# A change to a kernel

A Trainium2 kernel in raw Bass. Each change is traced through the code before it is run; then its result is given, and at the end why.

## The inputs

From the reference program:

~~~python
kernel_name = 'mk_lm_tower_d1_tok_ids256_r4_71a524'
~~~

The reference program's inputs, by name, type and shape:

~~~text
x: int32 [32, 512]
mask_BS_i0_1: int32 [32, 512]
itok_BS_0_299: int32 [32, 512]
L0_tok_skill_w: float32 [21]
L0_tok_skill_b: float32 [21]
L0_tok_att_w: float32 [21]
L0_tok_att_b: float32 [21]
L0_tok_mast_w: float32 [22]
L0_tok_mast_b: float32 [22]
L0_tok_proj_w: float32 [64, 64]
L0_tok_proj_b: float32 [64]
L0_attn_E: float32 [64, 256]
L0_attn_Dx: float32 [256, 64]
L0_attn_Dy: float32 [256, 64]
L0_ffn_gamma: float32 [64]
L0_ffn_beta: float32 [64]
L0_ffn_Wr: float32 [64, 8]
L0_ffn_br: float32 [8]
L0_ffn_W1: float32 [8, 64, 128]
L0_ffn_b1: float32 [8, 128]
L0_ffn_W2: float32 [8, 128, 64]
L0_ffn_b2: float32 [8, 64]
~~~

## The kernel

This version passes the check below. Parts that the changes do not touch are left out, as marked.

~~~python
from contextlib import ExitStack
import numpy as np
import concourse.bass as bass
from concourse import mybir
F32 = mybir.dt.float32
F16 = mybir.dt.float16
BF16 = mybir.dt.bfloat16
I32 = mybir.dt.int32
U32 = mybir.dt.uint32
ALU = mybir.AluOpType
ACT = mybir.ActivationFunctionType
AX_X = mybir.AxisListType.X
P = 128
B, S = 32, 512
C = S // P
J = B * C
D = 64
NS = 256
NK = NS // P
E = 8
HID = 128
NP = E // 2
# ... lines 23 to 25 left out
PIECES = 3
KF = NF * PIECES * PIECES
DECAY = 0.97
EPS = 1e-5
L1_EPS = 1e-12
RSQRT_SEED = float(0x5F3759DF)
OFF = [0, 512, 896, 1152]
WIDE = [S - P * sc for sc in range(C)]
CAUSAL = OFF[-1] + WIDE[-1]
GROUP = 8
NG = J // GROUP
# ... lines 37 to 40 left out
    def __init__(self, eng, sem, base=0):
        self.eng, self.sem, self.base, self.n = eng, sem, base, 0
# ... lines 43 to 45 left out
    def last(self):
        self.eng.wait_ge(self.sem, self.base + self.n)
def wait(eng, sem, value):
    if not isinstance(value, int) or value > 0:
        eng.wait_ge(sem, value)
def program(nc, x, r, skill_w, skill_b, att_w, att_b, mast_w, mast_b, proj_w, proj_b, Ea, Dx, Dy, gamma, beta,
            Wr, br, W1, b1, W2, b2, ident, masks, decays, out):
    with ExitStack() as ctx:
        def sb(name, shape, dt=F32):
            return ctx.enter_context(nc.sbuf_tensor(name, shape, dt))
        def sem(name):
            return ctx.enter_context(nc.semaphore(name))
        def scratch(name, shape, dt):
# ... lines 59 to 65 stand in the diff
        xi, ri = sb("xi", [J, P], I32), sb("ri", [J, P], I32)
        xf, rf = sb("xf", [J, P]), sb("rf", [J, P])
        ident_f, mask_sb = sb("ident_f", [P, P]), sb("mask_sb", [P, 2 * P])
        causal_f = mask_sb[:, P:2 * P]
        ident_h, ident_b = sb("ident_h", [P, P], F16), sb("ident_b", [P, P], BF16)
        upto_b = sb("upto_b", [P, P], BF16)
        dec = sb("dec", [P, 2 * C + E])
        fold_f = sb("fold_f", [P, D])
        skill_T, right_T = sb("skill_T", [P, J]), sb("right_T", [P, J])
        skill_row = sb("skill_row", [J, P], BF16)
        right_parts = sb("right_parts", [P, J, 4], BF16)
# ... lines 77 to 79 left out
        table = sb("table", [NF, D + NS])
        table_c, table_cT = sb("table_c", [NF, D]), sb("table_cT", [D, NF])
        table_m = sb("table_m", [NF, 1])
        table_p = sb("table_p", [NF, PIECES, D + NS], BF16)
# ... lines 84 to 90 stand in the diff
        bet_wide = sb("bet_wide", [D, P])
        w1_sb, w1g = sb("w1_sb", [D, E, HID]), sb("w1g", [D, E, HID])
        w1T = sb("w1T", [HID, E, D])
        w1_scale, w1_inv = sb("w1_scale", [HID, E]), sb("w1_inv", [HID, E])
        w1_p = sb("w1_p", [HID, 2, E, 2, D], F16)
        w1k = sb("w1k", [P, 2, E, HID], F16)
        b1_sb, b1T = sb("b1_sb", [E, HID]), sb("b1T", [HID, E])
        w2_sb = sb("w2_sb", [HID, E, D])
        b2_sb, b2_pair = sb("b2_sb", [NP, P]), sb("b2_pair", [P, NP])
        wr_sb, wr_g, wr_r = sb("wr_sb", [P, E]), sb("wr_g", [P, E]), sb("wr_r", [P, E])
        wr_p = sb("wr_p", [P, PIECES, E], BF16)
        br_sb = sb("br_sb", [P, E])
        attempts = sb("attempts", [P, J])
        valid, feat_t = sb("valid", [P, J]), sb("feat_t", [P, J])
        feat = sb("feat", [P, NF, J])
        feat_r = sb("feat_r", [P, NF, J])
        stat_h0 = sb("stat_h0", [P, J, 6])
        mean_h0, var_h0 = sb("mean_h0", [P, J]), sb("var_h0", [P, J])
# ... lines 109 to 115 stand in the diff
        feat_k = sb("feat_k", [P, J * P], BF16)
        same = sb("same", [P, 2, C * (S + P)], BF16)
        def over(array, at, *shape):
# ... lines 119 to 126 stand in the diff
        factor = over(same_flat, 0, 2, S)
        xs = over(parts_flat, 2 * S, NK, S)
        pm = over(parts_flat, 9 * S, CAUSAL)
        ub, ub_t = over(same_flat, 2 * S, C, D), over(same_flat, 2 * S + C * D, C, D)
        aT, a_sq, ones_d = sb("aT", [P, 2 * P]), sb("a_sq", [P, 2 * P]), sb("ones_d", [P, 2, 2])
        ys = over(parts_flat, 4 * S, NK, S)
# ... lines 133 to 139 left out
        x_p, xT = sb("x_p", [P, C, 2 * D], F16), [sb("xT_even", [P, S], F16), sb("xT_odd", [P, S], F16)]
# ... lines 141 to 144 left out
        wb = [over(skill_rows[:], E * S, NP, S), over(parts_flat, 12 * S, NP, S)]
        hid = over(skill_rows[:], 0, E, S)
        tm = over(skill_rows[:], (E + NP) * S, NP, S)
        half, acc = over(parts_flat, 6 * S, 2, S), over(parts_flat, 8 * S, S)
        o_sb = sb("o_sb", [P, C, D])
# ... lines 150 to 158 stand in the diff
        ids_ready, gammas_in, wide_beta = sem("ids_ready"), sem("gammas_in"), sem("wide_beta")
        pe_tok_T, pe_wT, pe_bias = sem("pe_tok_T"), sem("pe_wT"), sem("pe_bias")
        projT_in, pe_tab, tab_c_in, pe_tabT, tabT_in, pe_g, table_ready = (
# ... lines 162 to 175 stand in the diff
        pe_xT, pe_lg, pe_hid, pe_zz, pe_wT2, pe_fold = (
            sem("pe_xT"), sem("pe_lg"), sem("pe_hid"), sem("pe_zz"), sem("pe_wT2"), sem("pe_fold"))
        ac_off, ac_aT, ac_sq, ac_xh, ac_xT = sem("ac_off"), sem("ac_aT"), sem("ac_sq"), sem("ac_xh"), sem("ac_xT")
        ac_gelu, ac_tanh, ac_wT = sem("ac_gelu"), sem("ac_tanh"), sem("ac_wT")
# ... lines 180 to 199 left out
        def wide(ap, n):
            return ap.unsqueeze(2).to_broadcast([ap.shape[0], ap.shape[1], n])
# ... lines 202 to 208 left out
        def _(sp):
            sp.dma_start(xi[:], x.rearrange("b (c p) -> (b c) p", p=P)).then_inc(ld_x, 16)
            sp.dma_start(ri[:], r.rearrange("b (c p) -> (b c) p", p=P)).then_inc(ld_x, 16)
            sp.dma_start(ident_f[:], ident).then_inc(ld_c, 16)
            sp.dma_start(mask_sb[:], masks).then_inc(ld_c, 16)
            sp.dma_start(dec[:], decays).then_inc(ld_c, 16)
            sp.dma_start(proj_sb[:], proj_w).then_inc(ld_w, 16)
            sp.dma_start(projb[:], proj_b.unsqueeze(0)).then_inc(ld_w, 16)
            sp.wait_ge(zeroed, 1)
            sp.dma_start(s4[0:D3, 0:1], skill_w.unsqueeze(1)).then_inc(ld_w, 16)
            sp.dma_start(s4[D3:2 * D3, 1:2], att_w.unsqueeze(1)).then_inc(ld_w, 16)
            sp.dma_start(s4[2 * D3:D, 2:3], mast_w.unsqueeze(1)).then_inc(ld_w, 16)
            sp.dma_start(s4[0:D3, 3:4], skill_b.unsqueeze(1)).then_inc(ld_w, 16)
            sp.dma_start(s4[D3:2 * D3, 3:4], att_b.unsqueeze(1)).then_inc(ld_w, 16)
            sp.dma_start(s4[2 * D3:D, 3:4], mast_b.unsqueeze(1)).then_inc(ld_w, 16)
            sp.dma_start(dx_sb[:], Dx.rearrange("(k p) d -> p k d", p=P)).then_inc(ld_w, 16)
            sp.wait_ge(rows_ready, 1)
            sp.dma_start(skill_row_d, skill_row[:]).then_inc(st_rows, 16)
            sp.wait_ge(st_rows, 16)
            rows = skill_row_d.rearrange("j p -> (j p)").unsqueeze(0)
            n = J * P // 4
            for q in range(4):
                sp.dma_start(skill_rows[:, q * n:(q + 1) * n],
                             rows[:, q * n:(q + 1) * n].to_broadcast([P, n])).then_inc(ld_rows[q], 16)
            sp.wait_ge(table_ready, 1)
            sp.dma_start(table_d, table_p[:]).then_inc(st_table, 16)
            sp.wait_ge(st_table, 16)
            sp.wait_ge(table_zeroed, 1)
            for g in range(PIECES):
# ... lines 238 to 251 stand in the diff
                wait(sp, dv_x, 2 * b)
                row = factor_d[bass.ds(b, 1)].rearrange("o two t -> o (two t)")
                sp.dma_start(factor.rearrange("p two t -> p (two t)"), row.to_broadcast([P, 2 * S]))\
                  .then_inc(ld_factor, 16)
            def store(b):
                sp.wait_ge(dv_out, b + 1)
                sp.dma_start(out[bass.ds(b, 1)].rearrange("o (c p) d -> p (o c) d", p=P), o_sb[:]).then_inc(st_out, 16)
            def spread(b, side):
# ... lines 260 to 262 left out
                for n in range(2):
                    rows = w_d[side:side + 1].rearrange("o (q two) t -> o two q t", two=2)[:, n]
                    sp.dma_start(wb[side][n * D:(n + 1) * D], rows.to_broadcast([D, NP, S])).then_inc(ld_wb, 16)
            def turn(i, att, rt, done, ahead, side):
                if ahead:
                    load_factor(i + 1)
                if rt:
# ... lines 270 to 276 stand in the diff
            turn(3, True, True, False, True, 1)
            with sp.Fori(0, B // 2 - 3) as two:
                turn(2 * two + 4, True, True, True, True, 0)
                turn(2 * two + 5, True, True, True, True, 1)
# ... lines 281 to 286 left out
            sp.wait_ge(st_out, 16 * B)
        @block.gpsimd
        def _(pool):
            pool.memset(s4[:], 0.0).then_inc(zeroed, 1)
            pool.dma_start(gam2[0:D, :], gamma.unsqueeze(1)).then_inc(ld_w3, 16)
            pool.dma_start(gam2[D:P, :], gamma.unsqueeze(1)).then_inc(ld_w3, 16)
            pool.dma_start(bet[:], beta.unsqueeze(1)).then_inc(ld_w3, 16)
            pool.dma_start(wr_sb[0:D, :], Wr).then_inc(ld_w3, 16)
            pool.dma_start(wr_sb[D:P, :], Wr).then_inc(ld_w3, 16)
            pool.dma_start(br_sb[:], br.unsqueeze(0).to_broadcast([P, E])).then_inc(ld_w3, 16)
# ... lines 297 to 302 stand in the diff
                    pool.wait_ge(h0_in, NG)
                wait(pool, po_ub, b)
                pool.tensor_tensor(ub_t[:], h_of(b), wide(mean_h0[:, bass.ds(b * C, C)], D), ALU.subtract)\
                    .then_inc(po_in, 1)
            def weighted_input(b):
                wait(pool, pe_a, b)
                pool.wait_ge(po_in, b + 1)
                pool.tensor_tensor(ub[:], ub_t[:], wide(u_scale[:, bass.ds(b * C, C)], D), ALU.mult).then_inc(po_ub, 1)
            def z_scale(b):
                pool.wait_ge(dv_var_z, b + 1)
                pool.tensor_tensor(t_z[:, 3, :], t_z[:, 2, :], power[:], ALU.pow).then_inc(po_z_scale, 1)
            def centred(b):
                pool.wait_ge(dv_h, b + 1)
                wait(pool, po_xc, b)
                pool.tensor_tensor(h_scale[:], t_h[:, 2, :], power[:], ALU.pow).then_inc(po_h_scale, 1)
                pool.tensor_tensor(xc_t[:], h_of(b), wide(h_mean[:], D), ALU.subtract).then_inc(po_xt, 1)
# ... lines 319 to 321 left out
                pool.tensor_tensor(xc[:], xc_t[:], wide(h_scale[:], D), ALU.mult).then_inc(po_xc, 1)
            def centred_low(b):
                pool.wait_ge(ac_xh, b + 1)
                pool.tensor_tensor(x_p[:, :, D:2 * D], xc[:], x_p[:, :, 0:D], ALU.subtract).then_inc(po_xl, 1)
            def add_pairs(b, n):
                pool.wait_ge(dv_tm, NP * b + 2 * n + 2)
                wait(pool, po_acc, b)
                pool.tensor_tensor(half[:, n, :], tm[:, 2 * n, :], tm[:, 2 * n + 1, :], ALU.add).then_inc(po_half, 1)
            def add_halves(b):
                pool.wait_ge(po_half, 2 * b + 2)
                wait(pool, pe_fold, b)
                pool.tensor_tensor(acc[:], half[:, 0, :], half[:, 1, :], ALU.add).then_inc(po_acc, 1)
            def turn(i, att, res, rt, mlp, done, ahead, side):
# ... lines 335 to 343 left out
                    centred_input(i + 1)
                if res:
                    centred_low(i - 1)
                if ahead:
# ... lines 348 to 353 stand in the diff
            turn(1, True, True, False, False, False, True, 1)
            turn(2, True, True, True, False, False, True, 0)
            turn(3, True, True, True, True, False, True, 1)
            with pool.Fori(0, B // 2 - 3) as two:
                turn(2 * two + 4, True, True, True, True, True, True, 0)
                turn(2 * two + 5, True, True, True, True, True, True, 1)
# ... lines 360 to 364 left out
            add_pairs(B - 1, 1)
            add_halves(B - 1)
        @block.scalar
# ... lines 368 to 374 stand in the diff
            act.wait_ge(ld_c, 48)
            act.activation(tanh_g[:], dec[:, 0:C], ACT.Gelu)
            zeros = feat_parts[:].rearrange("p j n -> p (j n)").bitcast(F32).rearrange("p (a b) -> p a b", b=P)
            act.activation(zeros, ident_f[:].unsqueeze(1).to_broadcast([P, J // 2, P]), ACT.Copy, scale=0.0)\
               .then_inc(parts_zeroed, 1)
            def group(g, side):
                act.wait_ge(pe_h0, g + 1)
                act.activation(h_all[:, bass.ds(g * GROUP * D, GROUP * D)], h0_bank[side][:, :], ACT.Copy)\
                   .then_inc(h0_in, 1)
                for n in range(GROUP // 2 - 1):
                    act.wait_ge(pe_g2, (GROUP // 2) * g + n + 1)
                    for k in range(2):
                        pre = bank[2 + n][:, k * NS:(k + 1) * NS]
                        act.activation(pre, pre, ACT.Relu,
                                       accum_out=upd_sum[:, bass.ds(g * GROUP + 2 * n + k, 1)]).then_inc(sum_a, 1)
# ... lines 390 to 395 stand in the diff
                act.activation(pm[:, OFF[sc] + P:OFF[sc] + WIDE[sc]], n_bank[sc % 2][:, P:WIDE[sc]], ACT.Copy)\
                   .then_inc(ac_off, 1)
            def attn_T(b):
                act.wait_ge(pe_a, b + 1)
                wait(act, pe_y, NK * b)
                act.activation(aT[:], az[:, 0:2 * P], ACT.Copy).then_inc(ac_aT, 1)
# ... lines 402 to 404 left out
            def centred_high(b):
                act.wait_ge(po_xc, b + 1)
                wait(act, pe_xT, b)
                act.activation(x_p[:, :, 0:D], xc[:], ACT.Copy).then_inc(ac_xh, 1)
            def centred_T(b, side):
                act.wait_ge(pe_xT, b + 1)
                wait(act, pe_hid, E * (b - 1))
                act.activation(xT[side][:], ly_x, ACT.Copy).then_inc(ac_xT, 1)
            def gelu(b, e):
                if isinstance(b, int) and b + e == 0:
                    act.wait_ge(weights_in, 1)
                act.wait_ge(pe_hid, E * b + e + 1)
                wait(act, pe_zz, NP * (b - 1) + e // 2 + 1)
                act.activation(hid[:, e, :], h_bank[e % 2][:, :], ACT.Gelu, bias=b1T[:, e:e + 1],
                               scale=w1_scale[:, e:e + 1]).then_inc(ac_gelu, 1)
# ... lines 420 to 422 left out
            def weights_T(b):
                act.wait_ge(pe_wT2, b + 1)
                wait(act, st_w, 16 * b)
                wait(act, dv_tm, NP * (b - 1))
                act.activation(wT[:], ly_w[0:C * E, :], ACT.Copy).then_inc(ac_wT, 1)
            def z_copy(b):
                act.wait_ge(pe_z, b + 1)
                wait(act, dv_h, b)
                act.activation(zv_sb[:], az_zv, ACT.Copy).then_inc(ac_z, 1)
# ... lines 432 to 479 left out
        def _(dve):
            s = Steps(dve, dve_set)
            def op(instruction):
                s.done(instruction)
                s.last()
            def rsqrt(y, v, t, chain):
                chain.done(dve.tensor_scalar(y.bitcast(I32), v.bitcast(I32), -0.5, RSQRT_SEED, ALU.mult, ALU.add))
                for _ in range(3):
                    chain.last()
                    chain.done(dve.tensor_tensor(t, y, y, ALU.mult))
                    chain.last()
                    chain.done(dve.scalar_tensor_tensor(t, t, -0.5, v, ALU.mult, ALU.mult))
                    chain.last()
                    chain.done(dve.scalar_tensor_tensor(y, t, 1.5, y, ALU.add, ALU.mult))
# ... lines 494 to 510 left out
            dve.tensor_copy(ident_h[:], ident_f[:]).then_inc(ids_ready, 1)
            dve.tensor_copy(ident_b[:], ident_f[:]).then_inc(ids_ready, 1)
# ... lines 513 to 525 left out
            dve.tensor_tensor(right_parts[:, :, 3], feat_t[:], right_parts[:, :, 2], ALU.subtract).then_inc(tok_in, 1)
# ... lines 527 to 533 left out
            dve.tensor_scalar(table_c[:], table[:, 0:D], table_m[:, 0:1], None, ALU.subtract).then_inc(tab_c_in, 1)
# ... lines 535 to 543 left out
            def equal(b, side):
# ... lines 545 to 551 left out
                dve.tensor_tensor(own, own, upto_b[:].unsqueeze(1).to_broadcast([P, C, P]), ALU.mult)\
                   .then_inc(same_in, 1)
# ... lines 554 to 586 left out
            dve.nop().then_inc(feats_in, 1)
# ... lines 588 to 591 left out
            def group(g, side):
# ... lines 593 to 596 left out
                dve.wait_ge(pe_g2, (GROUP // 2) * (g + 1))
                for k in range(2):
                    at = g * GROUP + GROUP - 2 + k
                    pre = bank[5][:, k * NS:(k + 1) * NS]
                    dve.tensor_scalar(pre, pre, 0.0, None, ALU.max, ALU.add,
                                      accum_out=upd_sum[:, bass.ds(at, 1)]).then_inc(sum_v, 1)
                dve.wait_ge(h0_bn, GROUP * (g + 1))
                dve.tensor_copy(stat_h0[:, bass.ds(g * GROUP, GROUP), :], stat_g[:, side]).then_inc(h0_stats, 1)
# ... lines 605 to 609 left out
            with dve.Fori(1, NG // 2 - 1) as pair:
# ... lines 611 to 614 left out
            features(NG - 1, 1)
            group(NG - 2, 0)
            group(NG - 1, 1)
            dve.wait_ge(h0_stats, NG)
            dve.wait_ge(sum_v, 2 * NG)
            dve.wait_ge(sum_a, (GROUP - 2) * NG)
            mean(stat_h0, mean_h0[:], feat_t[:], s)
# ... lines 622 to 692 stand in the diff
                    dve.wait_ge(pe_pre, NK * b + k + 1)
                    dve.scalar_tensor_tensor(relu_b[:, k, :], n_bank[k][:, :], 0.0, factor[:, 1, :], ALU.max, ALU.mult)\
                       .then_inc(dv_relu, 1)
                for k in range(NK):
                    dve.wait_ge(dv_relu, NK * b + k + 1)
                    dve.tensor_tensor_scan(xs[:, k, :], factor[:, 0, :], relu_b[:, k, :], 0.0, ALU.mult, ALU.add)\
# ... lines 699 to 704 left out
            def finish(b):
                dve.wait_ge(pe_fold, b + 1)
                wait(dve, st_out, 16 * b)
                dve.tensor_tensor(o_sb[:], ly_y.rearrange("p (c d) -> p c d", c=C), h_of(b), ALU.add)\
# ... lines 709 to 712 left out
            def gate(b, half):
                dve.wait_ge(pe_y, 2 * b + half + 1)
# ... lines 715 to 732 left out
            def z_var(b, s):
                s.last()
                dve.scalar_tensor_tensor(t_z[:, 2, :], t_z[:, 1, :], EPS, t_z[:, 0, :], ALU.mult, ALU.add).then_inc(dv_var_z, 1)
# ... lines 736 to 740 left out
            def h_stats(b, s):
                s.last()
                dve.nop().then_inc(dv_passed, 1)
# ... lines 744 to 767 left out
            def largest(b, s):
                s.last()
                dve.nop().then_inc(dv_passed, 1)
                for c in range(C):
                    s.done(dve.max(top[:, c, :], lg[:, c, :]))
            def which(b, s):
                s.last()
                dve.tensor_tensor(gap[:], top[:, :, 0], top[:, :, 1], ALU.subtract).then_inc(dv_gap, 1)
# ... lines 776 to 791 left out
            def merge(b, s):
# ... lines 793 to 796 left out
                dve.tensor_tensor(w_flat[:, 0:C * E].rearrange("p (e c) -> p c e", c=C), pick[:, 0], pick[:, 1],
                                  ALU.add).then_inc(dv_w, 1)
            def weigh(b, q, side):
                dve.wait_ge(pe_zz, NP * b + q + 1)
# ... lines 801 to 805 left out
            def turn(i, att, res, rt, mlp, done, ahead, side):
# ... lines 807 to 826 left out
                if att:
                    diagonal(i, 2)
                if res:
# ... lines 830 to 835 stand in the diff
                    h_var(r, n)
                if rt:
                    which(t, m)
# ... lines 839 to 851 left out
                    scan(i + 1)
                if mlp:
                    weigh(k, 2, 1 - side)
# ... lines 855 to 870 stand in the diff
            turn(3, True, True, True, True, False, True, 1)
            with dve.Fori(0, B // 2 - 3) as two:
                turn(2 * two + 4, True, True, True, True, True, True, 0)
                turn(2 * two + 5, True, True, True, True, True, True, 1)
# ... lines 875 to 881 left out
        def _(pe):
            pe.wait_ge(ld_c, 48)
            pe.wait_ge(ints_f, 2)
            pe.transpose(bank[1][:, 0:P], xf[:], ident_f[:])
            pe.transpose(bank[1][:, P:2 * P], rf[:], ident_f[:]).then_inc(pe_tok_T, 1)
# ... lines 887 to 896 left out
            pe.transpose(bank[3][0:D, D:D + NF], table_c[:], ident_f[0:NF, 0:NF]).then_inc(pe_tabT, 1)
            pe.wait_ge(tabT_in, 1)
            pe.matmul(bank[3][0:NF, P:P + NS], table_cT[:], dxT[:], start=True, stop=True).then_inc(pe_g, 1)
            def count(b, side):
                pe.wait_ge(same_in, b + 1)
# ... lines 902 to 919 left out
            def group(g, side):
                pe.wait_ge(featT_in, g + 1)
                wait(pe, h0_bn, GROUP * (g - 1))
# ... lines 923 to 926 left out
                for n in range(GROUP // 2):
                    if n < GROUP // 2 - 1:
                        wait(pe, sum_a, (GROUP - 2) * g + (2 * n + 2 - (GROUP - 2)) if not isinstance(g, int) or g
                             else 0)
                    else:
                        wait(pe, sum_v, 2 * g)
                    for k in range(2):
                        last = pe.matmul(bank[2 + n][:, k * NS:(k + 1) * NS],
                                         feat_k[:, bass.ds((g * GROUP + 2 * n + k) * P, P)],
                                         table_k[:, D:D + NS], start=True, stop=True)
                    last.then_inc(pe_g2, 1)
            pe.wait_ge(feats_in, 1)
            pe.wait_ge(ld_table, 16 * PIECES * PIECES)
# ... lines 940 to 944 left out
            with pe.Fori(1, NG // 2 - 1) as pair:
                features(2 * pair + 1, 1)
                group(2 * pair, 0)
                features(2 * pair + 2, 0)
                group(2 * pair + 1, 1)
# ... lines 950 to 975 stand in the diff
                    pe.matmul(n_bank[k][:, :], table_k[:, D + k * P:D + (k + 1) * P],
                              feat_k[:, bass.ds(b * S, S)], start=True, stop=True).then_inc(pe_pre, 1)
            def scores(b, sc):
                if sc == 0:
                    pe.wait_ge(dv_x, NK * (b + 1))
# ... lines 981 to 983 left out
                for k in range(NK):
                    last = pe.matmul(n_bank[sc % 2][:, 0:WIDE[sc]], xs[:, k, sc * P:(sc + 1) * P],
                                     xs[:, k, sc * P:S], start=(k == 0), stop=(k == NK - 1))
                last.then_inc(pe_s, 1)
            def values(b):
# ... lines 989 to 995 left out
                def weights(half, sc):
                    rows = pm[:, OFF[sc]:OFF[sc] + WIDE[sc]]
# ... lines 998 to 1002 left out
                two, second = slice(0, 2 * P), slice(P, 2 * P)
                block(0, 0, two, True, False)
                block(1, 0, two, True, False)
                block(0, 1, second, False, False)
                block(1, 1, two, False, False)
# ... lines 1008 to 1010 left out
            def y_core(b):
                pe.wait_ge(ac_aT, b + 1)
                if isinstance(b, int) and b == 0:
                    pe.wait_ge(attn_w_in, 1)
                for k in range(NK):
                    for half in range(2):
                        rows = slice(half * D, (half + 1) * D)
                        last = pe.matmul(n_bank[half][:, k * 2 * P:(k + 1) * 2 * P], dyT[rows, k * P:(k + 1) * P],
                                         aT[rows, :], start=True, stop=True)
                        if k == NK - 1:
# ... lines 1021 to 1026 stand in the diff
                last.then_inc(pe_var, 1)
            def z_out(b, chunks):
                pe.wait_ge(dv_y, 2 * NK * (b + 1))
                for c in chunks:
                    for k in range(NK):
                        last = pe.matmul(az[:, c * D:(c + 1) * D], ys[:, k, c * P:(c + 1) * P], eT[:, k, :],
                                         start=(k == 0), stop=(k == NK - 1))
                if c == C - 1:
                    last.then_inc(pe_z, 1)
            def centred_T(b):
                pe.wait_ge(po_xl, b + 1)
                wait(pe, dv_w, b)
                wait(pe, ac_wT, b)
                wait(pe, dv_out, b - 2)
                for c in range(C):
                    last = pe.transpose(ly_x[:, c * P:(c + 1) * P], x_p[:, c, :], ident_h[:])
# ... lines 1043 to 1049 stand in the diff
                    last = pe.matmul(ly[:, c * n:(c + 1) * n], xT[side][:, c * P:(c + 1) * P],
# ... lines 1051 to 1056 stand in the diff
                pe.matmul(h_bank[e % 2][:, :], w1k[:, 1, e, :], xT[side][:], start=False, stop=True).then_inc(pe_hid, 1)
            def expert_out(b, q):
                pe.wait_ge(ac_gelu, E * b + 2 * q + 2)
                wait(pe, dv_tm, NP * b + q - 1)
# ... lines 1061 to 1063 left out
            def weights_T(b):
                pe.wait_ge(dv_w, b + 1)
                wait(pe, dv_out, b - 2)
                pe.transpose(ly_w, w_flat[:], ident_f[:]).then_inc(pe_wT2, 1)
            def fold(b):
                pe.wait_ge(po_acc, b + 1)
                if isinstance(b, int):
# ... lines 1071 to 1077 left out
            def turn(i, att, res, rt, mlp, done, ahead, side):
# ... lines 1079 to 1120 left out
                if att:
                    z_out(i, range(C // 2, C))
                if mlp:
                    expert_out(k, 2)
# ... lines 1125 to 1138 stand in the diff
            turn(3, True, True, True, True, False, True, 1)
            with pe.Fori(0, B // 2 - 3) as two:
                turn(2 * two + 4, True, True, True, True, True, True, 0)
                turn(2 * two + 5, True, True, True, True, True, True, 1)
# ... lines 1143 to 1151 left out
def constants():
    row, col = np.arange(P)[:, None], np.arange(P)[None, :]
    t = (np.arange(P)[:, None] + P * np.arange(C)[None, :]).astype(np.float64)
    decays = np.concatenate([DECAY ** (-1.0 - t), EPS * DECAY ** (-2.0 * t), np.tile(np.arange(E), (P, 1))], axis=1)
# ... lines 1156 to 1173 left out
~~~

## The check

Each version is built for the chip and then run in the instruction-level simulator with its race detector on. The run must end, and the outputs must be finite and agree with the reference within bounds. A version can fail by a data race, a semaphore race, a deadlock, NaN or inf, wrong values, a read of memory that it has not written, or a refusal by the build. The simulator fills memory that was never written with NaN and refuses most reads of bytes that still belong to an earlier tile. The race detector takes semaphore waits and drains, with what follows from them, as order. Queue order serves between TensorE's matmuls and transposes, except in the row-tile case below; on another engine it does not order a compute instruction's write after an earlier compute instruction's read, whatever the distance. It also counts as data races, when nothing orders them, two engines on one PSUM bank and 32-partition quadrant, reads included; two matmuls from different row tiles of one tiling mode into one bank and quadrant; and two Pool instructions in which different Q7 cores both read or both write the same 16 partitions, the cores being counted from each operand's start partition. A wait on an engine's compute instruction covers its earlier compute instructions. Most reads of SBUF or PSUM bytes last written under another tensor's name are refused, padding included.

## Change 1, to the kernel above

~~~diff
--- before.py
+++ after.py
@@ -59,7 +59,6 @@
             return nc.dram_tensor(name, shape, dt, kind="Internal").ap()
         bank = [ctx.enter_context(nc.psum_tensor(f"bank{n}", [P, 512], F32)) for n in range(8)]
         skill_row_d = scratch("skill_row_d", (J, P), BF16)
-        upd_d = scratch("upd_d", (J, 2, P), F32)
         factor_d = scratch("factor_d", (B, 2, S), F32)
         w_d = scratch("w_d", (2, E, S), F32)
         table_d = scratch("table_d", (NF, PIECES, D + NS), BF16)
@@ -84,7 +83,7 @@
         table_r = sb("table_r", [NF, D + NS])
         table_k = sb("table_k", [P, D + NS], BF16)
         dx_sb, dxT = sb("dx_sb", [P, NK, D]), sb("dxT", [D, NS])
-        dy_sb, dyT = sb("dy_sb", [P, NK, D]), sb("dyT", [P, NS])
+        dyT = sb("dyT", [P, NS])
         dy_two = sb("dy_two", [P, NK, 2, D])
         e_sb, eT, e_mean = sb("e_sb", [D, NS]), sb("eT", [P, NK, D]), sb("e_mean", [P, NK])
         gam2, bet = sb("gam2", [P, 1]), sb("bet", [D, 1])
@@ -109,7 +108,8 @@
         rstd, u_scale = sb("rstd", [P, J]), sb("u_scale", [P, J])
         newton = sb("newton", [P, J])
         stat_g = sb("stat_g", [P, 2, GROUP, 6])
-        upd_sum, upd_T = sb("upd_sum", [P, J]), sb("upd_T", [J, 2, P])
+        upd_sum = sb("upd_sum", [P, J])
+        first, power_j = sb("first", [B, P]), sb("power_j", [P, J])
         h_all = sb("h_all", [P, J * D])
         skill_rows = sb("skill_rows", [P, J * P], BF16)
         feat_parts = sb("feat_parts", [P, J, P], BF16)
@@ -119,8 +119,9 @@
             n = int(np.prod(shape))
             flat = array.bitcast(F32)[:, at:at + n]
             return flat.rearrange("p (a b) -> p a b", a=shape[0]) if len(shape) == 2 else flat
-        row_u, row_w, row_nz, row_any, row_one, row_d, row_rstd, row_zero = (
-            over(skill_rows[0:B, :], n * S, S) for n in range(8))
+        row_w, row_nz, row_any, row_one, row_d, row_zero = (over(skill_rows[0:B, :], n * S, S) for n in range(6))
+        row_past = over(skill_rows[0:B, :], 6 * S, S + 1)
+        row_u, row_rstd = bank[6][0:B, :], bank[2][0:B, :]
         parts_flat = feat_parts[:].rearrange("p j n -> p (j n)")
         same_flat = same[:].rearrange("p side n -> p (side n)")
         relu_b = over(parts_flat, 0, NK, S)
@@ -150,9 +151,11 @@
         ld_x, ld_c, ld_w, ld_w2 = sem("ld_x"), sem("ld_c"), sem("ld_w"), sem("ld_w2")
         ld_w3 = sem("ld_w3")
         ld_rows = [sem(f"ld_rows{n}") for n in range(4)]
-        ld_table, ld_row_u, ld_factor = sem("ld_table"), sem("ld_row_u"), sem("ld_factor")
-        st_rows, st_table, st_upd, st_factor, st_out = (sem("st_rows"), sem("st_table"), sem("st_upd"),
-                                                        sem("st_factor"), sem("st_out"))
+        ld_table, ld_factor = sem("ld_table"), sem("ld_factor")
+        st_rows, st_table, st_factor, st_out = sem("st_rows"), sem("st_table"), sem("st_factor"), sem("st_out")
+        pool_set, first_set, rows_set, ones_set = sem("pool_set"), sem("first_set"), sem("rows_set"), sem("ones_set")
+        pe_ed, ac_ed, pe_row, ac_row = sem("pe_ed"), sem("ac_ed"), sem("pe_row"), sem("ac_row")
+        var_in, router_in, scale_steps, pe_w1T = sem("var_in"), sem("router_in"), sem("scale_steps"), sem("pe_w1T")
         zeroed, table_zeroed, w_zeroed = sem("zeroed"), sem("table_zeroed"), sem("w_zeroed")
         st_w, ld_wb = sem("st_w"), sem("ld_wb")
         ints_f, rows_ready = sem("ints_f"), sem("rows_ready")
@@ -162,14 +165,14 @@
             sem("projT_in"), sem("pe_tab"), sem("tab_c_in"), sem("pe_tabT"), sem("tabT_in"), sem("pe_g"),
             sem("table_ready"))
         parts_in, pe_parts, weights_in = sem("parts_in"), sem("pe_parts"), sem("weights_in")
-        dve_set, attn_w_in, dy_in = sem("dve_set"), sem("attn_w_in"), sem("dy_in")
+        dve_set, attn_w_in = sem("dve_set"), sem("attn_w_in")
         tok_in = sem("tok_in")
         same_raw, same_in, pe_counts = sem("same_raw"), sem("same_in"), sem("pe_counts")
         feats_in, pe_featT, featT_in = sem("feats_in"), sem("pe_featT"), sem("featT_in")
         pe_h0, pe_g2 = sem("pe_h0"), sem("pe_g2")
         h0_in, sum_a, sum_v, h0_stats = sem("h0_in"), sem("sum_a"), sem("sum_v"), sem("h0_stats")
         h0_bn, parts_zeroed = sem("h0_bn"), sem("parts_zeroed")
-        upd_in, pe_updT, updT_in = sem("upd_in"), sem("pe_updT"), sem("updT_in")
+        upd_in, pe_updT = sem("upd_in"), sem("pe_updT")
         factors_in, scales_in = sem("factors_in"), sem("scales_in")
         pe_pre, pe_s, pe_a, pe_y, pe_var, pe_z = (sem("pe_pre"), sem("pe_s"), sem("pe_a"), sem("pe_y"), sem("pe_var"),
                                                   sem("pe_z"))
@@ -238,14 +241,9 @@
                 for piece in range(PIECES):
                     row = NF * (PIECES * g + piece)
                     sp.dma_start(table_k[row:row + NF, :], table_d[:, g, :]).then_inc(ld_table, 16)
-            sp.wait_ge(updT_in, 1)
-            sp.dma_start(upd_d, upd_T[:]).then_inc(st_upd, 16)
-            sp.wait_ge(st_upd, 16)
-            for n, row in enumerate((row_u, row_rstd)):
-                sp.dma_start(row.rearrange("b (c p) -> b c p", p=P),
-                             upd_d[:, n, :].rearrange("(b c) p -> b c p", c=C)).then_inc(ld_row_u, 16)
             sp.wait_ge(factors_in, 1)
             sp.dma_start(factor_d[:, 0, :], row_nz).then_inc(st_factor, 16)
+            sp.wait_ge(factors_in, 2)
             sp.dma_start(factor_d[:, 1, :], row_w).then_inc(st_factor, 16)
             sp.wait_ge(st_factor, 32)
             def load_factor(b):
@@ -270,7 +268,6 @@
                     spread(i - 2, side)
                 if done:
                     store(i - 4)
-            load_factor(0)
             turn(0, True, False, False, True, 0)
             turn(1, True, False, False, True, 1)
             turn(2, True, True, False, True, 0)
@@ -297,6 +294,32 @@
             pool.memset(w_flat[:], 0.0).then_inc(w_zeroed, 1)
             pool.memset(power[:], -0.5).then_inc(pool_steps, 1)
             pool.wait_ge(pool_steps, 1)
+            pool.wait_ge(zeroed, 1)
+            pool.memset(power_j[:], -0.5).then_inc(pool_set, 1)
+            pool.memset(first[:], 0.0).then_inc(pool_set, 1)
+            pool.memset(ones_d[:], 0.0).then_inc(pool_set, 1)
+            pool.wait_ge(pool_set, 3)
+            pool.memset(first[0:1, :], 1.0).then_inc(first_set, 1)
+            pool.wait_ge(first_set, 1)
+            for top_half, cols in ((0, (0, 1)), (1, (1, 0))):
+                for n, col in enumerate(cols):
+                    pool.memset(ones_d[top_half * D:(top_half + 1) * D, n, col:col + 1], 1.0 / D).then_inc(ones_set, 1)
+                    pool.wait_ge(ones_set, 2 * top_half + n + 1)
+            pool.wait_ge(same_in, B)
+            pool.memset(row_zero, 0.0).then_inc(rows_set, 1)
+            pool.memset(row_one[:, 0:3], DECAY / L1_EPS).then_inc(rows_set, 1)
+            pool.memset(row_past[:, 0:1], 0.0).then_inc(rows_set, 1)
+            pool.wait_ge(rows_set, 3)
+            def input_scales():
+                pool.wait_ge(var_in, 1)
+                pool.tensor_scalar(u_scale[:], var_h0[:], 1.0 + EPS, EPS * EPS, ALU.mult, ALU.add)\
+                    .then_inc(scale_steps, 1)
+                pool.wait_ge(scale_steps, 1)
+                pool.tensor_tensor(u_scale[:], u_scale[:], power_j[:], ALU.pow).then_inc(scale_steps, 1)
+                pool.wait_ge(scale_steps, 2)
+                scales = u_scale[:].rearrange("p (b c) -> p b c", c=C)
+                pool.tensor_tensor(scales, scales, dec[:, 0:C].unsqueeze(1).to_broadcast([P, B, C]), ALU.mult)\
+                    .then_inc(scales_in, 1)
             def centred_input(b):
                 if isinstance(b, int) and b == 0:
                     pool.wait_ge(scales_in, 1)
@@ -348,6 +371,7 @@
                     weighted_input(i + 1)
                 if mlp:
                     add_pairs(i - 3, 0)
+            input_scales()
             centred_input(0)
             weighted_input(0)
             turn(0, True, False, False, False, False, True, 0)
@@ -368,7 +392,8 @@
         def _(act):
             act.dma_start(w1_sb[:], W1.rearrange("e d h -> d e h")).then_inc(ld_w2, 16)
             act.dma_start(b1_sb[:], b1).then_inc(ld_w2, 16)
-            act.dma_start(dy_sb[:], Dy.rearrange("(k p) d -> p k d", p=P)).then_inc(ld_w2, 16)
+            for n in range(2):
+                act.dma_start(dy_two[:, :, n, :], Dy.rearrange("(k p) d -> p k d", p=P)).then_inc(ld_w2, 16)
             act.dma_start(e_sb[:], Ea).then_inc(ld_w2, 16)
             act.dma_start(w2_sb[:], W2.rearrange("e h d -> h e d")).then_inc(ld_w2, 16)
             act.dma_start(b2_sb[:], b2.rearrange("(q two) d -> q (two d)", two=2)).then_inc(ld_w2, 16)
@@ -390,6 +415,12 @@
             with act.Fori(0, NG // 2) as pair:
                 group(2 * pair, 0)
                 group(2 * pair + 1, 1)
+            act.wait_ge(pe_ed, 1)
+            act.activation(eT[:].rearrange("p k d -> p (k d)"), bank[5][:, P:2 * P], ACT.Copy).then_inc(ac_ed, 1)
+            act.activation(dyT[:], bank[4][:, 0:NS], ACT.Copy).then_inc(ac_ed, 1)
+            for n, rows in enumerate((bank[3], bank[7])):
+                act.wait_ge(pe_row, n + 1)
+                act.activation(factor[:, n, :], rows[:, :], ACT.Copy).then_inc(ac_row, 1)
             def off_diagonal(b, sc):
                 act.wait_ge(dv_diag, C * b + sc + 1)
                 wait(act, pe_a, b)
@@ -622,71 +653,73 @@
             s.last()
             variance(stat_h0, var_h0[:], feat_t[:], s)
             s.last()
+            dve.nop().then_inc(var_in, 1)
             op(dve.tensor_scalar(feat_t[:], var_h0[:], EPS, None, ALU.add))
             rsqrt(rstd[:], feat_t[:], newton[:], s)
             s.last()
             dve.tensor_tensor(upd_sum[:], upd_sum[:], rstd[:], ALU.mult).then_inc(upd_in, 1)
-            dve.wait_ge(pe_updT, 1)
-            dve.tensor_copy(upd_T[:].rearrange("j two p -> j (two p)"), bank[1][:, 0:2 * P]).then_inc(updT_in, 1)
             def power_of_two(scale, inverse):
                 op(dve.tensor_scalar(scale, scale, 1e-30, None, ALU.max))
                 op(dve.tensor_scalar(scale.bitcast(I32), scale.bitcast(I32), EXP_MASK, None, ALU.bitwise_and))
                 op(dve.reciprocal(inverse, scale))
-            dve.wait_ge(ld_w2, 16 * 6)
+            dve.wait_ge(ld_w2, 16 * 7)
             dve.wait_ge(ld_w3, 16 * 6)
-            op(dve.tensor_copy(dy_two[:, :, 0, :], dy_sb[:]))
-            dve.tensor_copy(dy_two[:, :, 1, :], dy_sb[:]).then_inc(dy_in, 1)
-            dve.tensor_scalar(w1g[:], w1_sb[:], gam2[0:D, 0:1], None, ALU.mult).then_inc(gammas_in, 1)
             op(dve.memset(bet_wide[:], 0.0))
             dve.tensor_scalar(bet_wide[:], bet_wide[:], bet[:, 0:1], None, ALU.add).then_inc(wide_beta, 1)
-            op(dve.tensor_scalar(wr_g[:], wr_sb[:], gam2[:, 0:1], None, ALU.mult))
-            op(dve.tensor_copy(wr_p[:, 0, :], wr_g[:]))
-            op(dve.tensor_tensor(wr_r[:], wr_g[:], wr_p[:, 0, :], ALU.subtract))
-            op(dve.tensor_copy(wr_p[:, 1, :], wr_r[:]))
-            op(dve.tensor_tensor(wr_p[:, 2, :], wr_r[:], wr_p[:, 1, :], ALU.subtract))
-            op(dve.memset(ones_d[:], 0.0))
-            for half, cols in ((0, (0, 1)), (1, (1, 0))):
-                for n, col in enumerate(cols):
-                    op(dve.memset(ones_d[half * D:(half + 1) * D, n, col:col + 1], 1.0 / D))
-            dve.wait_ge(pe_bias, 1)
-            op(dve.tensor_copy(b1T[:], bank[5][:, 16:24]))
-            op(dve.tensor_copy(b2_pair[:], bank[5][:, 24:24 + NP]))
-            op(dve.tensor_tensor(b1T[:], b1T[:], bank[5][:, 0:E], ALU.add))
-            op(dve.tensor_tensor(br_sb[:], br_sb[:], bank[5][:, E:2 * E], ALU.add))
-            op(dve.tensor_copy(eT[:].rearrange("p k d -> p (k d)"), bank[5][:, P:2 * P]))
+            grow = DECAY / L1_EPS
+            dve.wait_ge(rows_set, 3)
+            dve.wait_ge(pe_updT, 1)
+            op(dve.tensor_scalar(row_nz, row_u, 0.0, None, ALU.is_gt))
+            op(dve.tensor_tensor_scan(row_any, row_nz, row_zero, 0.0, ALU.max, ALU.add))
+            op(dve.tensor_scalar(row_w, row_u, grow, DECAY, ALU.mult, ALU.min))
+            op(dve.scalar_tensor_tensor(row_w[:, 3:S], row_any[:, 0:S - 3], DECAY, row_w[:, 3:S], ALU.mult, ALU.max))
+            op(dve.tensor_scalar(row_one[:, 3:S], row_any[:, 0:S - 3], -grow, grow, ALU.mult, ALU.add))
+            op(dve.tensor_tensor_scan(row_past[:, 1:S + 1], row_one, row_w, 0.0, ALU.mult, ALU.add))
+            op(dve.scalar_tensor_tensor(row_d, row_past[:, 0:S], DECAY, row_u, ALU.min, ALU.add))
+            op(dve.tensor_scalar(row_d, row_d, L1_EPS, None, ALU.max))
+            op(dve.reciprocal(row_w, row_d))
+            op(dve.tensor_scalar(row_nz, row_w, DECAY, None, ALU.mult))
+            dve.nop().then_inc(factors_in, 1)
+            dve.wait_ge(pe_updT, 2)
+            dve.tensor_tensor(row_w, row_w, row_rstd, ALU.mult).then_inc(factors_in, 1)
+            dve.tensor_scalar(w1g[:], w1_sb[:], gam2[0:D, 0:1], None, ALU.mult).then_inc(gammas_in, 1)
+            dve.wait_ge(ac_ed, 2)
             op(dve.tensor_reduce(e_mean[:], eT[:], AX_X, ALU.add))
             op(dve.tensor_scalar(e_mean[:], e_mean[:], 1.0 / D, None, ALU.mult))
             op(dve.tensor_tensor(eT[:], eT[:], wide(e_mean[:], D), ALU.subtract))
-            op(dve.tensor_copy(dyT[:], bank[4][:, 0:NS]))
             dve.nop().then_inc(attn_w_in, 1)
-            grow = DECAY / L1_EPS
-            op(dve.memset(row_zero, 0.0))
-            op(dve.memset(row_one, 0.0))
-            op(dve.memset(row_d[:, 0:1], 0.0))
-            dve.wait_ge(ld_row_u, 32)
-            op(dve.tensor_scalar(row_w, row_u, 1.0 / L1_EPS, 1.0, ALU.mult, ALU.min))
-            op(dve.tensor_scalar(row_nz, row_u, 0.0, None, ALU.is_gt))
-            op(dve.tensor_tensor_scan(row_any, row_nz, row_zero, 0.0, ALU.max, ALU.add))
-            op(dve.tensor_copy(row_one[:, 3:S], row_any[:, 0:S - 3]))
-            op(dve.tensor_tensor(row_w, row_w, row_one, ALU.max))
-            op(dve.tensor_scalar(row_one, row_one, -grow, grow, ALU.mult, ALU.add))
-            op(dve.tensor_tensor_scan(row_any, row_one, row_w, 0.0, ALU.mult, ALU.add))
-            op(dve.tensor_scalar(row_d[:, 1:S], row_any[:, 0:S - 1], 1.0, DECAY, ALU.min, ALU.mult))
-            op(dve.tensor_tensor(row_d, row_d, row_u, ALU.add))
-            op(dve.tensor_scalar(row_d, row_d, L1_EPS, None, ALU.max))
-            op(dve.reciprocal(row_w, row_d))
-            op(dve.tensor_scalar(row_nz, row_w, DECAY, None, ALU.mult))
-            dve.tensor_tensor(row_w, row_w, row_rstd, ALU.mult).then_inc(factors_in, 1)
-            w1T_ps = bank[6][:, :].rearrange("h (e d) -> h e d", e=E)
-            op(dve.tensor_reduce(w1_scale[:], w1T_ps, AX_X, ALU.max, apply_absolute_value=True))
-            power_of_two(w1_scale[:], w1_inv[:])
-            op(dve.tensor_tensor(w1T[:], w1T_ps, wide(w1_inv[:], D), ALU.mult))
-            op(dve.tensor_copy(w1_p[:, 0, :, 0, :], w1T[:]))
-            op(dve.tensor_copy(w1_p[:, 0, :, 1, :], w1T[:]))
-            op(dve.tensor_tensor(w1_p[:, 1, :, 0, :], w1T[:], w1_p[:, 0, :, 0, :], ALU.subtract))
-            dve.tensor_copy(w1_p[:, 1, :, 1, :], w1_p[:, 1, :, 0, :]).then_inc(parts_in, 1)
+            def router_weights():
+                op(dve.tensor_scalar(wr_g[:], wr_sb[:], gam2[:, 0:1], None, ALU.mult))
+                op(dve.tensor_copy(wr_p[:, 0, :], wr_g[:]))
+                op(dve.tensor_tensor(wr_r[:], wr_g[:], wr_p[:, 0, :], ALU.subtract))
+                op(dve.tensor_copy(wr_p[:, 1, :], wr_r[:]))
+                op(dve.tensor_tensor(wr_p[:, 2, :], wr_r[:], wr_p[:, 1, :], ALU.subtract))
+                dve.wait_ge(pe_bias, 1)
+                op(dve.tensor_copy(b1T[:], bank[5][:, 16:24]))
+                op(dve.tensor_copy(b2_pair[:], bank[5][:, 24:24 + NP]))
+                op(dve.tensor_tensor(b1T[:], b1T[:], bank[5][:, 0:E], ALU.add))
+                op(dve.tensor_tensor(br_sb[:], br_sb[:], bank[5][:, E:2 * E], ALU.add))
+                dve.nop().then_inc(router_in, 1)
+            def expert_parts():
+                dve.wait_ge(pe_w1T, 1)
+                w1T_ps = bank[6][:, :].rearrange("h (e d) -> h e d", e=E)
+                op(dve.tensor_reduce(w1_scale[:], w1T_ps, AX_X, ALU.max, apply_absolute_value=True))
+                power_of_two(w1_scale[:], w1_inv[:])
+                op(dve.tensor_tensor(w1T[:], w1T_ps, wide(w1_inv[:], D), ALU.mult))
+                op(dve.tensor_copy(w1_p[:, 0, :, 0, :], w1T[:]))
+                op(dve.tensor_copy(w1_p[:, 0, :, 1, :], w1T[:]))
+                op(dve.tensor_tensor(w1_p[:, 1, :, 0, :], w1T[:], w1_p[:, 0, :, 0, :], ALU.subtract))
+                dve.tensor_copy(w1_p[:, 1, :, 1, :], w1_p[:, 1, :, 0, :]).then_inc(parts_in, 1)
+            def expert_weights():
+                dve.wait_ge(pe_parts, 1)
+                op(dve.tensor_copy(w1k[:, 0].rearrange("p e h -> p (e h)"), bank[2][:, :].bitcast(F16)))
+                dve.tensor_copy(w1k[:, 1].rearrange("p e h -> p (e h)"), bank[4][:, :].bitcast(F16))\
+                   .then_inc(weights_in, 1)
             def scan(b):
-                dve.wait_ge(ld_factor, 16 * (b + 1))
+                if isinstance(b, int) and b == 0:
+                    dve.wait_ge(ac_row, 2)
+                else:
+                    dve.wait_ge(ld_factor, 16 * b)
                 wait(dve, pe_s, C * b)
                 wait(dve, dv_y, 2 * NK * b)
                 for k in range(NK):
@@ -830,6 +863,12 @@
                     h_stats(r, n)
                 if att:
                     diagonal(i, 3)
+                if isinstance(i, int) and i == 0:
+                    router_weights()
+                if isinstance(i, int) and i == 1:
+                    expert_parts()
+                if isinstance(i, int) and i == 2:
+                    expert_weights()
                 if res:
                     h_halves(r, n)
                     h_parts(r, n)
@@ -855,16 +894,6 @@
                     weigh(k, 3, 1 - side)
                 assert n.n in (0, N_RES) and m.n in (0, N_MLP), (n.n, m.n)
             scan(0)
-            op(dve.tensor_scalar(feat_t[:], var_h0[:], 1.0 + EPS, EPS * EPS, ALU.mult, ALU.add))
-            rsqrt(u_scale[:], feat_t[:], newton[:], s)
-            s.last()
-            op(dve.tensor_tensor(u_scale[:].rearrange("p (b c) -> p b c", c=C),
-                                 u_scale[:].rearrange("p (b c) -> p b c", c=C),
-                                 dec[:, 0:C].unsqueeze(1).to_broadcast([P, B, C]), ALU.mult))
-            dve.nop().then_inc(scales_in, 1)
-            dve.wait_ge(pe_parts, 1)
-            op(dve.tensor_copy(w1k[:, 0].rearrange("p e h -> p (e h)"), bank[2][:, :].bitcast(F16)))
-            dve.tensor_copy(w1k[:, 1].rearrange("p e h -> p (e h)"), bank[3][:, :].bitcast(F16)).then_inc(weights_in, 1)
             turn(0, True, False, False, False, False, True, 0)
             turn(1, True, True, False, False, False, True, 1)
             turn(2, True, True, True, False, False, True, 0)
@@ -950,26 +979,48 @@
             features(NG - 1, 1)
             group(NG - 2, 0)
             group(NG - 1, 1)
-            pe.wait_ge(upd_in, 1)
-            pe.transpose(bank[1][:, 0:P], upd_sum[:], ident_f[:])
-            pe.transpose(bank[1][:, P:2 * P], rstd[:], ident_f[:]).then_inc(pe_updT, 1)
-            pe.wait_ge(ld_w2, 16 * 6)
-            pe.wait_ge(ld_w3, 16 * 6)
-            pe.wait_ge(wide_beta, 1)
-            for e in range(E):
-                pe.matmul(bank[5][:, e:e + 1], w1_sb[:, e, :], bet[:], start=True, stop=True)
-            pe.matmul(bank[5][:, E:2 * E], bet_wide[:], wr_sb[0:D, :], start=True, stop=True)
-            pe.transpose(bank[5][:, 16:24], b1_sb[:], ident_f[0:E, 0:E])
-            pe.transpose(bank[5][:, 24:24 + NP], b2_sb[:], ident_f[0:NP, 0:NP])
+            pe.wait_ge(ld_w2, 16 * 7)
+            pe.wait_ge(sum_a, (GROUP - 2) * NG)
+            pe.wait_ge(sum_v, 2 * NG)
             for k in range(NK):
                 pe.transpose(bank[5][:, P + k * D:P + (k + 1) * D], e_sb[:, k * P:(k + 1) * P], ident_f[0:D, 0:D])
-            pe.wait_ge(dy_in, 1)
             for k in range(NK):
-                pe.transpose(bank[4][:, k * P:(k + 1) * P], dy_two[:, k].rearrange("p two d -> p (two d)"), ident_f[:])
-            pe.wait_ge(gammas_in, 1)
-            for e in range(E):
-                last = pe.transpose(bank[6][:, e * D:(e + 1) * D], w1g[:, e, :], ident_f[0:D, 0:D])
-            last.then_inc(pe_bias, 1)
+                last = pe.transpose(bank[4][:, k * P:(k + 1) * P], dy_two[:, k].rearrange("p two d -> p (two d)"),
+                                    ident_f[:])
+            last.then_inc(pe_ed, 1)
+            pe.wait_ge(upd_in, 1)
+            for values_t, rows in ((upd_sum, row_u), (rstd, row_rstd)):
+                for c in range(C):
+                    last = pe.transpose(rows[:, c * P:(c + 1) * P], values_t[:].rearrange("p (b c) -> p c b", c=C)[:, c],
+                                        ident_f[:])
+                last.then_inc(pe_updT, 1)
+            def biases():
+                pe.wait_ge(ld_w3, 16 * 6)
+                pe.wait_ge(ac_ed, 2)
+                for e in range(E):
+                    pe.matmul(bank[5][:, e:e + 1], w1_sb[:, e, :], bet[:], start=True, stop=True)
+                pe.wait_ge(wide_beta, 1)
+                pe.matmul(bank[5][:, E:2 * E], bet_wide[:], wr_sb[0:D, :], start=True, stop=True)
+                pe.transpose(bank[5][:, 16:24], b1_sb[:], ident_f[0:E, 0:E])
+                pe.transpose(bank[5][:, 24:24 + NP], b2_sb[:], ident_f[0:NP, 0:NP]).then_inc(pe_bias, 1)
+            def first_factor():
+                pe.wait_ge(first_set, 1)
+                pe.wait_ge(factors_in, 1)
+                pe.matmul(bank[3][:, :], first[:], row_nz, start=True, stop=True).then_inc(pe_row, 1)
+                pe.wait_ge(factors_in, 2)
+                pe.matmul(bank[7][:, :], first[:], row_w, start=True, stop=True).then_inc(pe_row, 1)
+            def expert_T():
+                pe.wait_ge(gammas_in, 1)
+                for e in range(E):
+                    last = pe.transpose(bank[6][:, e * D:(e + 1) * D], w1g[:, e, :], ident_f[0:D, 0:D])
+                last.then_inc(pe_w1T, 1)
+            def expert_parts_T():
+                pe.wait_ge(parts_in, 1)
+                for part, target in enumerate((bank[2], bank[4])):
+                    for e in range(E):
+                        last = pe.transpose(target[:, :].bitcast(F16)[:, e * P:(e + 1) * P],
+                                            w1_p[:, part, e].rearrange("h u d -> h (u d)"), ident_h[:])
+                last.then_inc(pe_parts, 1)
             def update(b):
                 for k in range(NK):
                     wait(pe, dv_y, 2 * NK * b + NK * (k - 1))
@@ -1021,6 +1072,8 @@
                             last.then_inc(pe_y, 1)
             def attn_var(b):
                 pe.wait_ge(ac_sq, b + 1)
+                if isinstance(b, int) and b == 0:
+                    pe.wait_ge(ones_set, 4)
                 for n in range(2):
                     last = pe.matmul(az[:, C * D + 2 * n:C * D + 2 * n + 2], a_sq[:, n * P:(n + 1) * P], ones_d[:, n, :],
                                      start=True, stop=True)
@@ -1043,7 +1096,7 @@
                 last.then_inc(pe_xT, 1)
             def logits(b, side):
                 if isinstance(b, int) and b == 0:
-                    pe.wait_ge(weights_in, 1)
+                    pe.wait_ge(router_in, 1)
                 pe.wait_ge(ac_xT, b + 1)
                 n = PIECES * E
                 for c in range(C):
@@ -1051,6 +1104,8 @@
                                      wr_p[:].rearrange("p k e -> p (k e)"), start=True, stop=True)
                 last.then_inc(pe_lg, 1)
             def hidden(b, e, side):
+                if isinstance(b, int) and b + e == 0:
+                    pe.wait_ge(weights_in, 1)
                 pe.wait_ge(ac_xT, b + 1)
                 wait(pe, ac_gelu, E * b + e - 1)
                 pe.matmul(h_bank[e % 2][:, :], w1k[:, 0, e, :], xT[side][:], start=True, stop=False)
@@ -1125,14 +1180,12 @@
                     expert_out(k, 3)
                 if res:
                     logits(r, 1 - side)
-            pe.wait_ge(updT_in, 1)
+                if isinstance(i, int) and i == 1:
+                    expert_parts_T()
             update(0)
-            pe.wait_ge(parts_in, 1)
-            for part in range(2):
-                for e in range(E):
-                    last = pe.transpose(bank[2 + part][:, :].bitcast(F16)[:, e * P:(e + 1) * P],
-                                        w1_p[:, part, e].rearrange("h u d -> h (u d)"), ident_h[:])
-            last.then_inc(pe_parts, 1)
+            biases()
+            first_factor()
+            expert_T()
             turn(0, True, False, False, False, False, True, 0)
             turn(1, True, True, False, False, False, True, 1)
             turn(2, True, True, True, False, False, True, 0)
~~~

### Trace

1. The hunks, in order.
- `upd_d`, `dy_sb`, `upd_T` go; `first` [32,128] and `power_j` are new.
- `row_u` becomes `bank[6][0:B]`, `row_rstd` becomes `bank[2][0:B]`; `row_past` is 513 wide at `6*S` in `skill_rows`.
- New semaphores; `ld_row_u`, `st_upd`, `dy_in`, `updT_in` go.
- SP: the upd round trip and `load_factor(0)` go; `factors_in` counts to 2.
- Pool: memsets of `power_j`, `first`, `ones_d` and rows; `input_scales`.
- ACT: two DMAs into `dy_two`; copies of bank 5 to `eT`, bank 4 to `dyT`, banks 3 and 7 to `factor`.
- DVE: row arithmetic rewritten; `router_weights`, `expert_parts`, `expert_weights` move into turns 0, 1, 2; `scan(0)` waits on `ac_row`.
- PE: transposes reordered; `biases`, `first_factor`, `expert_T`, `expert_parts_T` (banks 2, 4); `wait_ge(updT_in, 1)` goes.

2. Counts. ACT issues w1, b1, dy twice, e, w2, b2: 7 DMAs, matching `16 * 7`. `ld_factor`: SP turn i loads row i+1, so row b is DMA number b, and `scan(b)` waits for 16·b: 16 at b=1, 496 at b=31. `load_factor(1)` waits `dv_x >= 2`, which follows `scan(0)`, which follows `ac_row >= 2`, so the ACT writes of `factor` precede the DMA.

3. Pool memsets. Do different Q7 cores write the same 16 partitions unordered? `ones_d[64:128]` is served by cores 0-3 counted from its start, the full memset by cores 4-7. `wait_ge(pool_set, 3)` lies between them, and each partial memset is followed by its `ones_set` wait (1, 2, 3, 4). The row memsets all start at partition 0. They overwrite `skill_rows` after `same_in >= B`; which lines read `skill_rows` in `equal` is left out. `row_one[:, 3:S]` is written by the DVE and `row_past[:, 1:513]` by the scan, each before its read.

4. `input_scales`. `var_in` rides a DVE `nop` that follows `s.last()`, so `var_h0` is complete. The three Pool steps are chained by `scale_steps` 1 and 2. `dec` is covered through the DVE, which waited on `sum_a` from ACT, which waited `ld_c >= 48`. The value is (var·(1+EPS)+EPS²)^-0.5 as before, and `ALU.pow` on Pool already appears in `z_scale`. The immediate two-op `tensor_scalar` has SBUF operands only.

5. Row arithmetic. The new `row_w` is min(u·grow, DECAY), which is DECAY times the old one; the max with `row_any`·DECAY is scaled alike. The scan is linear, so `row_past[t+1]` is DECAY·old[t], and min(`row_past[t]`, DECAY) equals DECAY·min(old[t-1], 1). `row_one[:, 0:3]` = grow equals the old −grow·0+grow. Each instruction takes one PSUM tensor at most (`row_u` or `row_rstd`), as the Trainium skill, "PSUM — Partial Sum Buffer", demands of VectorE. The transposes pick column c of `p c b`, giving [32,128] at `c*P`: token c·128+p of row b. Values agree.

6. Banks 4 and 5 at set-up. The PE transposes follow `sum_a >= 96` and `sum_v >= 32` (NG = 128/8 = 16), so the Relu work on banks 2-5 is done. ACT copies after `pe_ed`. `biases` writes bank 5 after `ac_ed >= 2`, and `router_weights` reads it after `pe_bias`. The `row_u` transposes into bank 6 follow `upd_in`; whether `h0_bank` is bank 6 or 7 is left out.

7. Banks 3, 7, 6 and 2. `first_factor` waits for `factors_in` 1 and 2; both increments come from the DVE in sequence, the first on a `nop` after a waited `op`. `first.T @ row` is [32,128] by [32,512], copying row 0 to all partitions. `expert_T` writes bank 6 after `factors_in >= 2`, which covers every DVE read of `row_u`. ACT reads bank 3, then bank 7, signalling `ac_row`. `scan(0)` waits for 2, and PE `scores(0, 0)` waits `dv_x >= 2`, so PE writes behind that wait are ordered after both reads.

8. `update(0)`. It lost `wait_ge(updT_in, 1)` and now directly follows the `row_rstd` transposes. Its `dv_y` waits are −2 and 0, both skipped. It writes `n_bank[0]` and `n_bank[1]` whole. Could these be banks in use? In the old code `scan(0)` reads `n_bank` with nothing ordering it against the PE transposes into banks 2 and 3, so `n_bank` is neither; likewise the old DVE reads of bank 6 were not ordered with `update(0)`. In the new code banks 3, 7, 5 and 6 are written by PE between `update(0)` and `scan(0)`. The mapping of `n_bank` is left out. If it were bank 4 or 5, the ACT copies signalled by `ac_ed` would be unordered with it; the removed `updT_in` wait guarded bank 1, which points to banks 0 and 1.

9. Deferred expert weights, cycle check. DVE `router_weights` in turn 0 needs `pe_bias`, issued before PE turn 0; `biases` needs `wide_beta`, given by the DVE before its `pe_updT` wait. `expert_T` needs `gammas_in`, given right after `factors_in` 2, before the `ac_ed` wait. DVE `expert_parts` in turn 1 needs only `pe_w1T`. PE `expert_parts_T` ends PE turn 1 and needs `parts_in`, given mid DVE turn 1 after `diagonal(1, 3)`. DVE `expert_weights` in turn 2 needs `pe_parts`; PE turn 1 needs no DVE work later than that of turn 1, such as `h_halves`, issued earlier. `hidden(0, 0)` runs in turn 3 (`mlp` first true there) and waits `weights_in`. `logits(0)` in turn 1 waits `router_in` from DVE turn 0. No cycle appears.

10. Banks borrowed during the loop. Bank 5 is held until DVE turn 0, bank 6 until mid DVE turn 1, banks 2 and 4 from the end of PE turn 1 until mid DVE turn 2. Are any of them `az`, `ly` or `n_bank`? `ly` is first written by `centred_T(0)` in PE turn 1, whose waits are `po_xl >= 1` and three skipped ones. `po_xl` descends from `dv_h >= 1`; whether that increment follows `expert_parts` is left out, though `h_halves` and `h_parts` come after it, and it lies in turn 1, after `router_weights`. `az` is used each turn and cannot be 2, 4 or 6 without corruption; the bank assignments stand in omitted lines. `h_bank` and the expert output banks are first written in turn 3 behind `weights_in`, which covers `expert_parts` and `expert_weights` on the DVE. The earlier reads of banks 2 and 4 (`row_rstd`, `dyT`) precede `parts_in` through DVE order and `ac_ed`.

11. Remaining reuse. SP reads `row_nz` and `row_w` into `factor_d`; `st_factor >= 32` precedes `load_factor(1)`, hence `scan(1)`, hence later writes of `hid` over those bytes. `dec` for Pool, `ones_d` for `attn_var(0)` (`ones_set >= 4`) and `b1T` for `gelu(0, 0)` (`weights_in`, later on the DVE than `router_weights`) each have a wait.

12. Weighing. The printed lines show no unordered access, no ambiguous wait, no cycle and no change of value. The riskiest new accesses are the transposes of `expert_parts_T` into banks 2 and 4 inside the loop, closed on entry by `pe.wait_ge(parts_in, 1)` and on exit by `pe.wait_ge(weights_in, 1)` in `hidden`, provided those banks belong to the expert stage. A bank conflict through the omitted mapping remains the likeliest failure. The forecast is a pass.

Verdict before the run: it passes the check (chance of passing: 57 in 100).

### Result

The version passed the check. It also gave the right result on a Trainium2 chip.

## Why change 1 passed

A near version failed with a data race:

~~~text
PsumBankConflict: PSUM bank conflict (core 0): PE WRITE(bank5) and the earlier Activation READ(bank5) both use PSUM bank 5, partitions 0-31, and nothing orders them: the earlier instruction is Activation instruction #122 and engine PE is only synchronized with Activation instructions through #121.
Prior Instruction I-688 : ACT Activation wait:S[pe_ed]>=1 out=[dt.float32@eT_set:[[128, 128], [1, 128]]] in=[dt.float32@bank5_set+128:[[512, 128], [1, 128]], 0, 1, 0] func=ActivationFunctionType.Copy  update:S[ac_ed]++1
[cut]
~~~

From that version to this one:

~~~diff
--- before.py
+++ after.py
@@ -997,4 +997,5 @@
             def biases():
                 pe.wait_ge(ld_w3, 16 * 6)
+                pe.wait_ge(ac_ed, 2)
                 for e in range(E):
                     pe.matmul(bank[5][:, e:e + 1], w1_sb[:, e, :], bet[:], start=True, stop=True)
~~~

`biases` writes `bank[5][:, e:e + 1]`, `E:2 * E`, `16:24` and `24:24 + NP`, columns 0 to 27. ScalarE now reads `bank[5][:, P:2 * P]`, columns 128 to 255, into `eT`. The bytes are disjoint, but the bank and quadrants are shared. The Trainium skill, "PSUM — Partial Sum Buffer", states the rule: two engines on one bank and quadrant collide, disjoint columns included. The message agrees with it.

In the earlier kernel VectorE made that copy after `dve.wait_ge(pe_bias, 1)`, behind all those TensorE writes. After the change the copy follows `pe_ed` and precedes `biases`, and `pe.wait_ge(ac_ed, 2)` orders them. Both increments ride ScalarE's two copies, and the `eT` copy is the first.

No other printed wait does this. `ld_w3` counts DMAs. VectorE raises `upd_in` and `wide_beta` before its own `wait_ge(ac_ed, 2)`. `sum_a` ends with the Relu instructions.

The near version lacks the line. Its message names I-688, the copy from `bank5_set+128` into `eT_set` that waits on `pe_ed`, as Activation #122, with PE synchronized only through #121. The PE write is not identified in the printed part; it is likely the first matmul of `biases`. The near version on a chip: not run.

The trace in hindsight. Step 6 decided it: "`biases` writes bank 5 after `ac_ed >= 2`". Step 12 ranked `expert_parts_T` as the riskiest access and did not name this one. The counts hold: 7 DMAs, 96, 32, 496, −2 and 0.

Five steps rested on left-out lines or a guess: step 3 (the reads of `skill_rows` in `equal`), step 6 (`h0_bank`), step 8 (`n_bank` as banks 0 and 1), step 9 (the turn of `hidden(0, 0)`) and step 10 (`az`, `ly`, `dv_h`). The pass settles that the race detector finds no conflict from the bank mapping. It does not show the mapping itself.

To carry over. When a PSUM evacuation moves to another engine or ahead of other TensorE writes, list every later TensorE write into that bank, disjoint columns included. Find for each a wait that descends from the copy's own increment, from that of a later compute instruction on its engine, or from an explicit drain there.
